# Moving the low half of the first key-weight piece from VectorE to GpSimd in the attention prologue, with the weight-split semaphore counts renumbered, and building the octal packing table later in the sparse FFN

A Trainium2 kernel in raw Bass, reviewed for correctness before it was run.

## The reference

~~~python
import numpy as np
import jax
import jax.numpy as jnp
def _softmax(x, axis=-1):
    return jax.nn.softmax(x, axis=axis)
def _gelu(x):
    return jax.nn.gelu(x, approximate=True)
def _silu(x):
    return jax.nn.silu(x)
def _sigmoid(x):
    return jax.nn.sigmoid(x)
def _layernorm(x, axis=-1, eps=1e-05):
    m = jnp.mean(x, axis=axis, keepdims=True)
    v = jnp.var(x, axis=axis, keepdims=True)
    return (x - m) / jnp.sqrt(v + eps)
def _scatter_add(tgt, idx, src, axis=0):
    return tgt.at[idx].add(src)
def _segment_sum(src, seg, n):
    return jax.ops.segment_sum(src, seg, n)
kernel_name = 'mk_flamingo_gated_d1_seqx_r4_3a1bd9'
def setup_inputs(seed: int=0):
    np.random.seed(seed)
    _w = jnp.asarray
    def _rec_inputs():
        import jax
        import jax.numpy as jnp
        _rk = jax.random.key(seed)
        x = 0.002226 + 0.9996 * jax.random.normal(jax.random.fold_in(_rk, 1), (16, 256, 256), jnp.float32)
        _lenS = 256 - jax.random.randint(jax.random.fold_in(_rk, 7), (16,), 0, max(1, 256 // 4) + 1, jnp.int32)
        _lenS2 = 77 - jax.random.randint(jax.random.fold_in(_rk, 8), (16,), 0, max(1, 77 // 4) + 1, jnp.int32)
        _ctx_1024P = jax.random.normal(jax.random.fold_in(_rk, 11), (16, 16, 256), jnp.float32)
        _ctx_1024c = jax.random.dirichlet(jax.random.fold_in(_rk, 511), 0.3 * jnp.ones((16,), jnp.float32), (16, 77))
        _ctx_1024t = jnp.einsum('bsk,bkd->bsd', _ctx_1024c, _ctx_1024P)
        _ctx_1024t = _ctx_1024t * jax.lax.rsqrt(jnp.mean(jnp.square(_ctx_1024t)) + 1e-12) * 0.953939
        ctx_1024 = -0.000125008 + 0.999885 * (_ctx_1024t + 0.3 * jax.random.normal(jax.random.fold_in(_rk, 611), (16, 77, 256), jnp.float32))
        _g = jax.random.normal(jax.random.fold_in(_rk, 9001), (2, 1), jnp.float32)
        _g = jnp.sign(_g) * jnp.maximum(jnp.abs(_g), 1.0) + (_g == 0) * 1.0
        g_xattn = _g[0]
        g_ffn = _g[1]
        return (x, ctx_1024, g_xattn, g_ffn)
    x, ctx_1024, g_xattn, g_ffn = _rec_inputs()
    def _L0_xattn_setup():
        import jax, jax.numpy as jnp
        import numpy as np
        B, M, N, DIM, DH, H = (8, 1024, 64, 256, 128, 8)
        INNER = DH * H
        EPS = 1e-05
        def _layernorm(x, g, b):
            mu = jnp.mean(x, axis=-1, keepdims=True)
            var = jnp.var(x, axis=-1, keepdims=True)
            return (x - mu) * jax.lax.rsqrt(var + EPS) * g + b
        key = jax.random.key(seed)
        ks = jax.random.split(key, 8)
        sd = 0.02
        return {'x': jax.random.normal(ks[0], (B, M, DIM), jnp.float32), 'latents': jax.random.normal(ks[1], (B, N, DIM), jnp.float32), 'gamma_media': jnp.ones((DIM,), jnp.float32), 'beta_media': jnp.zeros((DIM,), jnp.float32), 'gamma_lat': jnp.ones((DIM,), jnp.float32), 'beta_lat': jnp.zeros((DIM,), jnp.float32), 'Wq': jax.random.normal(ks[2], (DIM, INNER), jnp.float32) * sd, 'bq': jnp.zeros((INNER,), jnp.float32), 'Wkv': jax.random.normal(ks[3], (DIM, 2 * INNER), jnp.float32) * sd, 'bkv': jnp.zeros((2 * INNER,), jnp.float32), 'Wo': jax.random.normal(ks[4], (INNER, DIM), jnp.float32) * sd, 'bo': jnp.zeros((DIM,), jnp.float32)}
    _L0_xattn_all = _L0_xattn_setup()
    _L0_xattn_in = {k: v for k, v in _L0_xattn_all.items() if k in ('gamma_media', 'beta_media', 'gamma_lat', 'beta_lat', 'Wq', 'bq', 'Wkv', 'bkv', 'Wo', 'bo')}
    del _L0_xattn_all
    def _L0_ffn_setup():
        import jax, jax.numpy as jnp
        import numpy as np
        B, S, H = (2, 1024, 256)
        I = 128
        E = 8
        TOPK = 2
        NGROUP = 2
        TOPK_GROUP = 1
        ROUTED_SCALE = 1.0
        def _silu(x):
            return x * jax.nn.sigmoid(x)
        key = jax.random.key(seed)
        ks = jax.random.split(key, 9)
        def w(k, shape, s=0.05):
            return jax.random.normal(k, shape, dtype=jnp.float32) * s
        return {'hidden_states': jax.random.normal(ks[0], (B, S, H), dtype=jnp.float32), 'router_weight': w(ks[1], (E, H)), 'correction_bias': w(ks[2], (E,)), 'w_gate': w(ks[3], (E, H, I)), 'w_up': w(ks[4], (E, H, I)), 'w_down': w(ks[5], (E, I, H)), 'sw_gate': w(ks[6], (H, I)), 'sw_up': w(ks[7], (H, I)), 'sw_down': w(ks[8], (I, H))}
    _L0_ffn_all = _L0_ffn_setup()
    _L0_ffn_in = {k: v for k, v in _L0_ffn_all.items() if k in ('router_weight', 'correction_bias', 'w_gate', 'w_up', 'w_down', 'sw_gate', 'sw_up', 'sw_down')}
    del _L0_ffn_all
    return {'x': x, 'ctx_1024': ctx_1024, 'g_xattn': g_xattn, 'g_ffn': g_ffn, 'L0_xattn_gamma_media': _L0_xattn_in['gamma_media'], 'L0_xattn_beta_media': _L0_xattn_in['beta_media'], 'L0_xattn_gamma_lat': _L0_xattn_in['gamma_lat'], 'L0_xattn_beta_lat': _L0_xattn_in['beta_lat'], 'L0_xattn_Wq': _L0_xattn_in['Wq'], 'L0_xattn_bq': _L0_xattn_in['bq'], 'L0_xattn_Wkv': _L0_xattn_in['Wkv'], 'L0_xattn_bkv': _L0_xattn_in['bkv'], 'L0_xattn_Wo': _L0_xattn_in['Wo'], 'L0_xattn_bo': _L0_xattn_in['bo'], 'L0_ffn_router_weight': _L0_ffn_in['router_weight'], 'L0_ffn_correction_bias': _L0_ffn_in['correction_bias'], 'L0_ffn_w_gate': _L0_ffn_in['w_gate'], 'L0_ffn_w_up': _L0_ffn_in['w_up'], 'L0_ffn_w_down': _L0_ffn_in['w_down'], 'L0_ffn_sw_gate': _L0_ffn_in['sw_gate'], 'L0_ffn_sw_up': _L0_ffn_in['sw_up'], 'L0_ffn_sw_down': _L0_ffn_in['sw_down']}
def reference(x, ctx_1024, g_xattn, g_ffn, L0_xattn_gamma_media, L0_xattn_beta_media, L0_xattn_gamma_lat, L0_xattn_beta_lat, L0_xattn_Wq, L0_xattn_bq, L0_xattn_Wkv, L0_xattn_bkv, L0_xattn_Wo, L0_xattn_bo, L0_ffn_router_weight, L0_ffn_correction_bias, L0_ffn_w_gate, L0_ffn_w_up, L0_ffn_w_down, L0_ffn_sw_gate, L0_ffn_sw_up, L0_ffn_sw_down):
    import jax
    import jax.numpy as jnp
    def _L0_xattn_ref(x, latents, gamma_media, beta_media, gamma_lat, beta_lat, Wq, bq, Wkv, bkv, Wo, bo):
        import jax, jax.numpy as jnp
        import numpy as np
        B, M, N, DIM, DH, H = (8, 1024, 64, 256, 128, 8)
        INNER = DH * H
        EPS = 1e-05
        def _layernorm(x, g, b):
            mu = jnp.mean(x, axis=-1, keepdims=True)
            var = jnp.var(x, axis=-1, keepdims=True)
            return (x - mu) * jax.lax.rsqrt(var + EPS) * g + b
        b = x.shape[0]
        xn = _layernorm(x, gamma_media, beta_media)
        ln = _layernorm(latents, gamma_lat, beta_lat)
        q = ln @ Wq + bq
        kv_input = jnp.concatenate([xn, ln], axis=1)
        kv = kv_input @ Wkv + bkv
        k, v = jnp.split(kv, 2, axis=-1)
        def to_heads(t):
            return t.reshape(b, t.shape[1], H, DH).transpose(0, 2, 1, 3)
        q, k, v = (to_heads(q), to_heads(k), to_heads(v))
        q = q * DH ** (-0.5)
        sim = jnp.einsum('bhid,bhjd->bhij', q, k)
        attn = jax.nn.softmax(sim, axis=-1)
        out = jnp.einsum('bhij,bhjd->bhid', attn, v)
        out = out.transpose(0, 2, 1, 3).reshape(b, -1, INNER)
        return out @ Wo + bo
    def _L0_ffn_ref(hidden_states, router_weight, correction_bias, w_gate, w_up, w_down, sw_gate, sw_up, sw_down):
        import jax, jax.numpy as jnp
        import numpy as np
        B, S, H = (2, 1024, 256)
        I = 128
        E = 8
        TOPK = 2
        NGROUP = 2
        TOPK_GROUP = 1
        ROUTED_SCALE = 1.0
        def _silu(x):
            return x * jax.nn.sigmoid(x)
        b, s, h = hidden_states.shape
        x = hidden_states.reshape(-1, h)
        logits = x @ router_weight.T
        scores = jax.nn.sigmoid(logits)
        scores_for_choice = scores + correction_bias[None, :]
        e_per_g = E // NGROUP
        group_scores = jax.lax.top_k(scores_for_choice.reshape(-1, NGROUP, e_per_g), 2)[0].sum(-1)
        group_idx = jax.lax.top_k(group_scores, TOPK_GROUP)[1]
        group_mask = jax.nn.one_hot(group_idx, NGROUP, dtype=scores.dtype).sum(1)
        score_mask = jnp.repeat(group_mask, e_per_g, axis=1)
        masked = jnp.where(score_mask > 0, scores_for_choice, 0.0)
        topk_idx = jax.lax.top_k(masked, TOPK)[1]
        topk_w = jnp.take_along_axis(scores, topk_idx, axis=1)
        topk_w = topk_w / (topk_w.sum(-1, keepdims=True) + 1e-20)
        topk_w = topk_w * ROUTED_SCALE
        comb = (jax.nn.one_hot(topk_idx, E, dtype=x.dtype) * topk_w[..., None]).sum(1)
        g = jnp.einsum('th,ehi->tei', x, w_gate)
        u = jnp.einsum('th,ehi->tei', x, w_up)
        y = jnp.einsum('tei,eih->teh', _silu(g) * u, w_down)
        routed = jnp.einsum('teh,te->th', y, comb).reshape(b, s, h)
        shared = _silu(hidden_states @ sw_gate) * (hidden_states @ sw_up) @ sw_down
        return routed + shared
    x = x + jnp.tanh(g_xattn[0]) * _L0_xattn_ref(ctx_1024, _layernorm(x, axis=-1), L0_xattn_gamma_media, L0_xattn_beta_media, L0_xattn_gamma_lat, L0_xattn_beta_lat, L0_xattn_Wq, L0_xattn_bq, L0_xattn_Wkv, L0_xattn_bkv, L0_xattn_Wo, L0_xattn_bo)
    x = x + jnp.tanh(g_ffn[0]) * _L0_ffn_ref(_layernorm(x, axis=-1), L0_ffn_router_weight, L0_ffn_correction_bias, L0_ffn_w_gate, L0_ffn_w_up, L0_ffn_w_down, L0_ffn_sw_gate, L0_ffn_sw_up, L0_ffn_sw_down)
    return x
_drawn_inputs = setup_inputs
def setup_inputs(seed=0):
    import zlib
    import numpy as np
    out = dict(_drawn_inputs(seed))
    spreads = {'L0_xattn_gamma_media': (1.0, 0.6),
     'L0_xattn_beta_media': (0.0, 0.799),
     'L0_xattn_gamma_lat': (1.0, 0.6),
     'L0_xattn_beta_lat': (0.0, 0.358),
     'L0_xattn_bq': (0.0, 2.0),
     'L0_xattn_bkv': (0.0, 0.1),
     'L0_xattn_bo': (0.0, 0.1)}
    factors = {'L0_xattn_Wq': 8.0}
    for name, (base, spread) in spreads.items():
        noise = np.random.default_rng([zlib.crc32(name.encode()), seed]).standard_normal(out[name].shape)
        drawn = base * np.exp(spread * noise) if base else spread * noise
        out[name] = jnp.asarray(drawn.astype(out[name].dtype))
    for name, factor in factors.items():
        out[name] = (out[name] * factor).astype(out[name].dtype)
    return out
~~~

## The kernel before

This version passed the check below.

Parts that the change does not touch are left out, as marked.

~~~python
from contextlib import ExitStack
import concourse.bass as bass
from concourse import mybir
F32 = mybir.dt.float32
F32R = mybir.dt.float32r
ALU = mybir.AluOpType
ACT = mybir.ActivationFunctionType
AX = mybir.AxisListType
P = 128
EPS = 1e-5
BATCH, TOK, DIM = 16, 256, 256
MEDIA = 77
HEADS, DH = 8, 128
INNER = HEADS * DH
KEYS = TOK + MEDIA
KPAD = KEYS + 1
FC = DIM // P
TT = TOK // P
STEPS = BATCH * HEADS
VGROUPS = 6
VG_AT = {7: 0, 0: 1, 1: 2, 2: 3, 3: 4, 4: 5}
SCALE = float(DH) ** -0.5
EXP, I = 8, 128
RAW = 3 * FC * INNER + HEADS * DIM
RAW_DMAS = 8
TILES = BATCH * TT
RANKS = 2
SH = 2 * I
GUW = FC * EXP * 2 * I
ROWS = BATCH * TOK
REGION = P + ROWS
HDR = 4
ROW1 = HDR + DIM
PAIR = 2 * ROW1
FAR = 100000
ROUTED = BATCH - 3
SLOT = RANKS * EXP
EARLY = 9
INFO = 6
# ... lines 40 to 46 left out
def attention(nc, t, x_all, ident, raw, load_ffn, k):
    with ExitStack() as ctx:
        def sb(name, shape, dt=F32):
            return ctx.enter_context(nc.sbuf_tensor(name, shape, dt))
        def ps(name, shape):
            return ctx.enter_context(nc.psum_tensor(name, shape, F32))
        def sem(name):
            return ctx.enter_context(nc.semaphore(name))
        QO, KVO, OO = 0, FC * INNER, 3 * FC * INNER
        WN = OO + HEADS * DIM
        w_hi, w_lo = k.w_hi, k.w_lo
        def wide(w, n):
            if n == 0:
                return w[:, QO:KVO].rearrange("p (c n) -> p c n", c=FC)
            if n == 3:
                return w[:, OO:WN].rearrange("p (c n) -> p c n", c=HEADS)
            return w[:, KVO:OO].rearrange("p (c n) -> p c n", c=FC)[:, :, (n - 1) * INNER:n * INNER]
        PIECES = ((1, 0), (0, 0), (2, 0), (2, 1), (0, 1), (1, 1), (3, 0), (3, 1))
        HI_AT = {0: (6,), 1: (7,)}
        DVE_LO = (0, 1, 4)
        POOL_LO, POOL_LO_AT = (2, 3, 5, 6, 7), {0: (5,), 1: (6,), 2: (7,)}
        def piece(w, n):
            which, half = PIECES[n]
            if which == 3:
                return wide(w, 3)[:, half * 4:half * 4 + 4, :]
            return wide(w, which)[:, :, half * 512:half * 512 + 512]
        def wq(w, c, h):
            return wide(w, 0)[:, c, h * DH:(h + 1) * DH]
        def wk(w, c, h):
            return wide(w, 1)[:, c, h * DH:(h + 1) * DH]
        def wv(w, c, half):
            return wide(w, 2)[:, c, half * 512:(half + 1) * 512]
        def wo(w, h):
            return wide(w, 3)[:, h, :]
        VR = 4 * FC + 3 * HEADS
# ... lines 82 to 164 left out
        bias_ready, half_ready = sem("bias_ready"), sem("half_ready")
        whi_ready, wlo_ready, wlo_pool = sem("whi_ready"), sem("wlo_ready"), sem("wlo_pool")
        stats_ready, rstd_ready, rstd_step, z_ready = sem("stats_ready"), sem("rstd_ready"), sem("rstd_step"), sem("z_ready")
        bn_ready, bn2_ready, mv2_ready = sem("bn_ready"), sem("bn2_ready"), sem("mv2_ready")
# ... lines 169 to 188 left out
        JUDGED, COMPARED, ORDERED, PAIRED = 10, 6, 12, 4
# ... lines 190 to 197 left out
        SQUARE = [P, TT, EXP, EXP]
        base_by_rank = k.base[:, :].rearrange("p (k e) -> p k e", k=RANKS)
        LOOP0 = 4
        block = ctx.enter_context(nc.Block())
        @block.sync
        def _(sp):
# ... lines 204 to 224 left out
            sp.dma_start(x_all[:, 2 * TT:, :], x_tiles[:, 2 * TT:, :]).then_inc(x_in[2], 16)
            sp.wait_ge(wlo_ready, len(DVE_LO))
            sp.wait_ge(wlo_pool, len(POOL_LO))
            load_ffn(sp)
            sp.wait_ge(z_ready, 3 * 2)
# ... lines 230 to 247 left out
        def _(pool):
# ... lines 249 to 256 left out
            pool.wait_ge(id_ready, 1)
            pool.affine_select(out=ident[:, :], in_=ident[:, :], compare_op=ALU.not_equal, fill=1.0, base=0,
                               pattern=[[-1, P]], channel_multiplier=1).then_inc(id_ready, 1)
            def reciprocal_deviations(b):
                wide, r, back, shift = (rs[:, n, :] for n in range(4))
# ... lines 262 to 272 left out
            def masks_made():
# ... lines 274 to 277 left out
                for square in (k.before, k.sooner):
                    pool.affine_select(out=square[:, :, :], in_=square[:, :, :], compare_op=ALU.is_gt, fill=0.0, base=0,
                                       pattern=[[1, EXP], [-1, EXP]], channel_multiplier=0).then_inc(masks, 1)
                pool.affine_select(out=tri[:, :], in_=tri[:, :], compare_op=ALU.is_gt, fill=0.0, base=0,
                                   pattern=[[1, P]], channel_multiplier=-1).then_inc(masks, 1)
            def order_made():
                pool.wait_ge(masks, 6)
# ... lines 285 to 288 left out
            def starts_made():
                pool.iota(start_i[:, 0:EXP], pattern=[[REGION, EXP]], base=P, channel_multiplier=0).then_inc(masks, 1)
                pool.iota(start_i[:, EXP:EXP + TT], pattern=[[P, TT]], base=0, channel_multiplier=1).then_inc(masks, 1)
                pool.memset(one[:, :], 1.0).then_inc(masks, 1)
            def deviations2(b):
# ... lines 294 to 385 left out
            def empty_made():
                pool.wait_ge(wlo_ready, len(DVE_LO))
                pool.wait_ge(wlo_pool, len(POOL_LO))
                pool.memset(rowz[:, :, :], 0.0).then_inc(empty_ready, 1)
                pool.wait_ge(empty_ready, 1)
                pool.memset(rowz[:, 0, 2:HDR], float(FAR)).then_inc(empty_ready, 1)
            def split_ffn_lo(n):
                pool.wait_ge(fhi_ready, n + 1)
                pool.tensor_tensor(k.early(n, "lo"), k.early(n, "raw"), k.early(n, "hi").bitcast(F32), ALU.subtract).then_inc(flo_ready, 1)
            def split_lo(n):
                pool.wait_ge(whi_ready, n + 1)
                pool.tensor_tensor(piece(w_lo, n), piece(raw, n), piece(w_hi, n).bitcast(F32),
                                   ALU.subtract).then_inc(wlo_pool, 1)
            reciprocal_deviations(0)
            split_lo(2)
            split_lo(3)
            for h in range(HEADS):
                step(0, h)
                for n in POOL_LO_AT.get(h, ()):
                    split_lo(n)
                if h == 4:
                    masks_made()
                if h == 5:
                    order_made()
                if h == 6:
                    starts_made()
            empty_made()
# ... lines 413 to 427 left out
        def _(act):
# ... lines 429 to 525 left out
            def normalise2(b):
                if isinstance(b, int) and b == 1:
                    act.wait_ge(wlo_ready, len(DVE_LO))
                    act.wait_ge(wlo_pool, len(POOL_LO))
                act.wait_ge(shift2_ready, b)
                _wait(act, zcopied, b - 1)
# ... lines 532 to 606 left out
        def _(dve):
# ... lines 608 to 652 left out
            def consts_made():
# ... lines 654 to 656 left out
                for n in range(RANKS):
                    dve.tensor_copy(k.base0[:, n * EXP:(n + 1) * EXP], start_i[:, 0:EXP]).then_inc(consts, 1)
                    dve.tensor_copy(k.base[:, n * EXP:(n + 1) * EXP], start_i[:, 0:EXP]).then_inc(consts, 1)
                dve.tensor_copy(info[:, :, 2], start_i[:, EXP:EXP + TT]).then_inc(consts, 1)
                dve.wait_ge(rw_ready, 1)
# ... lines 662 to 706 left out
            def selected(b):
                _wait(dve, paired, PAIRED * (b - 3) + 2)
                dve.wait_ge(judged, JUDGED * (b - 2) + 9)
                dve.tensor_scalar(sel2[:, :, :], rank2[:, :, :], float(RANKS) - 0.5, None, ALU.is_lt).then_inc(judged, 1)
            def orders(b):
                _wait(dve, paired, PAIRED * (b - 3))
# ... lines 713 to 724 left out
            def places(b):
# ... lines 726 to 730 left out
                dve.wait_ge(ordered, r0 + 5)
                dve.tensor_tensor(k.base[:, :], ps_s[1][:, TT * SLOT:(TT + 1) * SLOT], k.base[:, :], ALU.add).then_inc(ordered, 1)
            def weights2(b):
                _wait(dve, info_copied, b - 3)
# ... lines 735 to 749 left out
            def next_rows(b):
                dve.wait_ge(info_copied, b - 2)
                dve.wait_ge(ordered, ORDERED * (b - 3) + 11)
                dve.tensor_scalar(info[:, :, 2], info[:, :, 2], float(TOK), None, ALU.add).then_inc(ordered, 1)
            def step(b, h):
                s = HEADS * b + h
# ... lines 756 to 812 left out
                if h == 6 and second:
                    compare_all(b, ALU.is_equal, EXP)
                if h == 7 and second:
                    selected(b)
# ... lines 817 to 866 left out
            def first_tokens_lo():
                dve.wait_ge(first_hi, 3)
                dve.tensor_tensor(ln_lo[:, 0, :], lnf[:, 0, :], ln_hi[:, 0, :].bitcast(F32), ALU.subtract).then_inc(first_hi, 1)
                dve.wait_ge(lnhi_ready, 1)
                dve.tensor_tensor(ln_lo[:, 1, :], lnf[:, 1, :], ln_hi[:, 1, :].bitcast(F32), ALU.subtract).then_inc(lnlo_ready, FC)
            def split_lo(n):
                dve.wait_ge(whi_ready, n + 1)
                dve.scalar_tensor_tensor(out=piece(w_lo, n), in0=piece(raw, n), scalar=SCALE if PIECES[n][0] == 0 else 1.0,
                                         in1=piece(w_hi, n).bitcast(F32), op0=ALU.mult,
                                         op1=ALU.subtract).then_inc(wlo_ready, 1)
            first_normalise()
            first_tokens()
            split_lo(0)
            first_tokens_lo()
            split_lo(1)
            k_part(0, 0, 0)
            q_part(0, 0, 0)
            split_lo(4)
            v_piece(0, 0)
            for h in range(HEADS):
                step(0, h)
                if h == 0:
                    dve.wait_ge(tg_ready, 1)
                    dve.tensor_scalar(tgbo[:, :], bo[:, :], tg[:, 0:1], None, ALU.mult).then_inc(tg_ready, 1)
            for b in range(1, LOOP0):
# ... lines 892 to 914 left out
        def _(pe):
# ... lines 916 to 926 left out
                elif bank is ps_v:
                    pe.wait_ge(tok_scaled, 2 * FC * b + 2)
                for i in range(TT):
                    pe.transpose(bank[:, i * P:(i + 1) * P], z[:, i, c * P:(c + 1) * P], ident[:, :])
                pe.transpose(bank[:, TOK:KEYS], z[0:MEDIA, 2, c * P:(c + 1) * P], ident[0:MEDIA, 0:MEDIA])\
                  .then_inc(tok_turned, 1)
            def project_qk(u, h, b):
                pe.wait_ge(lnlo_ready, FC * (b + 1))
                _wait(pe, qklo_ready, 2 * u - 1)
                product(ps_k[:, 0:KPAD], [(wk(w_hi, c, h), wk(w_lo, c, h), ln_hi[:, c, :], ln_lo[:, c, :])
                                          for c in range(FC)]).then_inc(qk_projected, 1)
                if isinstance(u, int) and u == 0:
                    pe.wait_ge(wlo_ready, 2)
                _wait(pe, qklo_ready, 2 * u)
                _wait(pe, olo_ready, u - 3)
                product(ps_qa[:, 0:TOK], [(wq(w_hi, c, h), wq(w_lo, c, h), ln_hi[:, c, 0:TOK], ln_lo[:, c, 0:TOK])
                                          for c in range(FC)]).then_inc(qk_projected, 1)
            def project_v(b, g):
                half, j = divmod(g, 3)
                if g == 0:
                    pe.wait_ge(tok_scaled, 2 * FC * (b + 1))
                else:
                    pe.wait_ge(vlo_ready, VGROUPS * b + g)
                j0, j1 = (j * P, (j + 1) * P) if j < 2 else (TOK, KEYS)
                product(ps_v[0:j1 - j0, :], [(ln_hi[:, c, j0:j1], ln_lo[:, c, j0:j1], wv(w_hi, c, half), wv(w_lo, c, half))
                                             for c in range(FC)]).then_inc(v_projected, 1)
            def project_out(b, h):
                s = HEADS * b + h
                hh = (h - 3) % HEADS
                par = (h - 3) % 2
                if isinstance(s, int) and s in (3, 7):
                    pe.wait_ge(wlo_pool, {3: 4, 7: 5}[s])
                pe.wait_ge(olo_ready, s - 2)
                if hh == 0:
                    _wait(pe, x2_ready, b)
                for i in range(TT):
                    for n, (a, m) in enumerate(((o_hi, w_hi), (o_hi, w_lo), (o_lo, w_hi))):
                        mm = pe.matmul(ps_y[:, i * DIM:(i + 1) * DIM], a[:, par, i * P:(i + 1) * P], wo(m, hh),
                                       start=hh == 0 and i == 0 and n == 0, stop=hh == HEADS - 1 and n == 2,
                                       skip_group_check=True)
                mm.then_inc(projected, 1)
            def attend(b, h):
                s = HEADS * b + h
                hh = (h - 2) % HEADS
# ... lines 971 to 1015 left out
            def step(b, h):
                s = HEADS * b + h
                if _live(s, STEPS):
                    pe.wait_ge(qklo_ready, 2 * (s + 1))
                    for i in range(TT):
                        _wait(pe, exp_ready, 2 * s - 1 + i)
                        if i == 1 and h == 0 and _live(b - 2, ROUTED):
                            pe.wait_ge(x2lo_ready, b - 1)
                        if i == 1 and h == 1 and _live(b - 2, ROUTED):
                            pe.wait_ge(logits2, b - 1)
                        if i == 1 and h == 2 and _live(b - 3, ROUTED):
                            pe.wait_ge(ordered, ORDERED * (b - 3) + 6)
                        product(ps_s[i][:, 0:KPAD], [(q_hi[:, h % 2, i * P:(i + 1) * P], q_lo[:, h % 2, i * P:(i + 1) * P],
                                                      k_hi[:, h % 2, :], k_lo[:, h % 2, :])]).then_inc(scored, 1)
                if isinstance(s, int) and s == 3:
                    pe.wait_ge(wlo_pool, 3)
                    pe.wait_ge(wlo_ready, 3)
                if _live(s + 1, STEPS):
                    project_qk(s + 1, (h + 1) % HEADS, b + 1 if h == HEADS - 1 else b)
                if _live(s - 1, STEPS):
                    if isinstance(s, int) and s == 1:
                        pe.wait_ge(const_ready, 2)
                    pe.wait_ge(norm0_ready, s)
                    pe.wait_ge(norm1_ready, s)
                    _wait(pe, ptlo_ready, s - 1)
                    for j in range(3):
                        j0, j1 = (j * P, (j + 1) * P) if j < 2 else (TOK, KEYS)
                        for i in range(TT):
                            mm = pe.transpose(ps_t[0:j1 - j0, j * TOK + i * P:j * TOK + (i + 1) * P],
                                              prob[:, (h - 1) % 2, i, j0:j1], ident[:, :])
                    mm.then_inc(p_turned, 1)
                if h == 7 and _live(b - 1, ROUTED):
                    turn2(b, s)
                if h == 0 and _live(b - 2, ROUTED):
                    route2(b, s)
                if h == 1 and _live(b - 3, ROUTED):
                    count2(b, s)
                bv = b + 1 if h == 7 else b
                if isinstance(b, int) and b == 0 and h == 2:
                    pe.wait_ge(wlo_pool, 2)
                if h in VG_AT and _live(bv, BATCH):
                    project_v(bv, VG_AT[h])
                if h == 5 and _live(b + 1, BATCH):
                    turn_tokens(b + 1, 0)
                last = isinstance(s, int) and s - 2 == STEPS - 1
                if last:
                    attend(b, h)
                if _live(s - 3, STEPS):
                    project_out(b, h)
                if _live(s - 2, STEPS) and not last:
                    attend(b, h)
                if h == 5 and _live(b + 1, BATCH):
# ... lines 1068 to 1075 left out
                x_hi, x_lo = k.near_slot(k.w_hi, d), k.near_slot(k.w_lo, d)
                for which in range(2):
                    cols = slice(which * I, (which + 1) * I)
                    mm = product(k.ps_g[:, d, which * TOK:(which + 1) * TOK], [
                        (k.weights("sh", "hi")[:, c, cols], k.weights("sh", "lo")[:, c, cols],
                         x_hi[:, c * TOK:(c + 1) * TOK], x_lo[:, c * TOK:(c + 1) * TOK]) for c in range(FC)])
                mm.then_inc(k.gu_done, 1)
            pe.wait_ge(id_ready, 2)
            pe.wait_ge(rows_in, 16 * 6)
            pe.transpose(ps_y[:, 0:VR], vec_rows[:, :], ident[0:VR, 0:VR]).then_inc(rows_turned, 1)
            for c, bank in enumerate((ps_v, ps_k)):
                turn_tokens(0, c, bank)
            pe.wait_ge(wlo_ready, 1)
            project_qk(0, 0, 0)
            pe.wait_ge(wlo_pool, 1)
            project_v(0, 0)
            for h in range(HEADS):
                step(0, h)
            for b in range(1, LOOP0):
                for h in range(HEADS):
                    step(b, h)
            with pe.Fori(LOOP0, ROUTED + 1) as b:
                for h in range(HEADS):
                    step(b, h)
            for b in range(ROUTED + 1, BATCH):
                for h in range(HEADS):
                    step(b, h)
# ... lines 1103 to 1106 left out
def sparse_ffn(nc, t, x_all, ident, k):
    with ExitStack() as ctx:
        def sb(name, shape, dt=F32):
            return ctx.enter_context(nc.sbuf_tensor(name, shape, dt))
        def ps(name, shape):
            return ctx.enter_context(nc.psum_tensor(name, shape, F32))
        def sem(name):
            return ctx.enter_context(nc.semaphore(name))
        DUOS = TILES // TT
        LATE = DUOS - ROUTED
        CHUNK = TT * LATE
        LATE0 = TT * ROUTED
        XTILES = TILES + EXP - 3
        XDUOS = RANKS * XTILES // TT
        UNITS = DUOS + XDUOS
        HALF = P // RANKS
        PACK = 8
        PACKS = HALF // PACK
        NB, NX, NY, NR, NR_OWN = 28, 16, 7, 6, 5
        NU = NB // TT
        SPLIT = (16, 21)
        KEEP = 4
        KEPT_FROM = (0, XTILES // TT)
        OUT_AT = {2: (0, 1), 3: (2, 3, 4, 5), 4: (6, 7, 8, 9),
                  18: (36,), 20: (37, 38), 21: (39, 40, 41, 42), 22: (43, 44, 45)}
        FAR_SLOTS = 3
        FIRST = SPLIT[0]
# ... lines 1134 to 1139 left out
        var_e = sb("var_e", [P, TT])
        tri_r, ones_r, base, infos = k.tri_r, k.ones_r, k.base, k.infos
        row_id = sb("row_id", [P, TILES], mybir.dt.int32)
        late = sb("late", [P, CHUNK, PAIR])
# ... lines 1144 to 1188 left out
        diag = k.w_hi[:, 3840:3840 + P]
        octal = k.spare[:, 1024:1152].rearrange("p (m n) -> p m n", n=PACK)
        pack_f = sb("pack_f", [P, RANKS * PACKS])
        pack_r = sb("pack_r", [P, RANKS * PACKS], F32R)
        which_r = sb("which_r", [P, 1], F32R)
        tab_row = sb("tab_row", [1, P + RANKS * PACKS], mybir.dt.int32)
        first_half = sb("first_half", [P, 1])
        nfull = sb("nfull", [P, EXP])
# ... lines 1197 to 1206 left out
        which_full = sb("which_full", [P, 1], F32R)
        tab_full = sb("tab_full", [1, RANKS * PACKS + P], mybir.dt.int32)
        skip = k.spare[:, 1152:1280]
        to_row = sb("to_row", [P, RANKS * XTILES], mybir.dt.int32)
# ... lines 1211 to 1232 left out
        sent_late = [sem(f"f_sent_late{n}") for n in range(RANKS)]
        octal_set = sem("f_octal")
        full = sem("f_full")
        tab, facts_ready, turned_tab, tab_ready, skip_ready = sem("f_tab"), sem("f_facts"), sem("f_turned_tab"), sem("f_tab_ready"), sem("f_skip")
# ... lines 1237 to 1241 left out
        ROUTE = 30
        ORDER = list(range(DUOS))
        UNIT = {d: g for g, d in enumerate(ORDER)}
        SENT = [d for d in ORDER if d < ROUTED]
        DOWN = (2, 0, 1, 3)
        DOWN_AT = {12: 0, 13: 1, 14: 2, 16: 3}
        FULL_AT, FULL_READ_AT = 4, 4
        FULL_MADE, FULL_TURNED, FULL_READ = 18, 19, 20
        COUNT_AT, TABLE_AT, READ_AT = 7, 11, 12
        STEPS_AT = {1: (0, 0, 3), 2: (1, 1, 2), 3: (1, 1, 2), 4: (1, 0, 0), 5: (2, 2, 2), 6: (2, 2, 2), 7: (2, 2, 1), 8: (2, 2, 2), 9: (2, 2, 2), 10: (2, 2, 1)}
# ... lines 1252 to 1304 left out
        def _(sp):
            def start_of(tile):
                rank_no, j = divmod(tile, XTILES)
                if tile < FIRST:
                    at = RANKS * PACKS + tile
                    return sp.value_load(tab_full[0:1, at:at + 1], min_val=0, max_val=EXP * REGION - P)
                return sp.value_load(tab_row[0:1, rank_no * HALF + j:rank_no * HALF + j + 1], min_val=0, max_val=EXP * REGION - P)
# ... lines 1312 to 1358 left out
        def _(pool):
            pool.memset(mhalf[:, :], -0.5).then_inc(consts, 1)
            pool.memset(eps[:, :], EPS).then_inc(consts, 1)
            pool.wait_ge(consts, 2)
            pool.tensor_tensor(var_e[:, :], k.mv2[:, :, 1], eps[:, :], ALU.add).then_inc(var_ready, 1)
            pool.wait_ge(var_ready, 1)
            pool.tensor_tensor(k.rstd[:, TILES - TT:], var_e[:, :], mhalf[:, :], ALU.pow).then_inc(var_ready, 1)
            pool.memset(resid[:, :, DIM:], 0.0).then_inc(pads, 1)
            pool.memset(yout[:, :, DIM:], 0.0).then_inc(pads, 1)
            pool.memset(late[:, :, ROW1 + DIM:], 0.0).then_inc(pads, 1)
            pool.iota(row_id[:, :], pattern=[[P, TILES]], base=0, channel_multiplier=1).then_inc(masks, 1)
            pool.iota(iota_i[:, 0:ROWS // P], pattern=[[P, ROWS // P]], base=0, channel_multiplier=0).then_inc(masks, 1)
            pool.iota(iota_i[:, 32:32 + EXP], pattern=[[REGION, EXP]], base=0, channel_multiplier=0).then_inc(masks, 1)
            pool.iota(iota_i[:, 40:40 + EXP], pattern=[[1, EXP]], base=0, channel_multiplier=0).then_inc(masks, 1)
            pool.iota(iota_i[:, 48:49], pattern=[[1, 1]], base=0, channel_multiplier=1).then_inc(masks, 1)
            for n in range(PACK):
                pool.memset(octal[:, :, n], float(8 ** n)).then_inc(octal_set, 1)
            pool.wait_ge(octal_set, PACK)
            pool.affine_select(out=octal[:, :, :], in_=octal[:, :, :], compare_op=ALU.is_equal, fill=0.0, base=0,
                               pattern=[[-PACK, RANKS * PACKS], [-1, PACK]], channel_multiplier=1).then_inc(octal_set, 1)
            pool.wait_ge(masks, 5)
            pool.tensor_copy(infos[:, LATE0:, 2], row_id[:, LATE0:]).then_inc(late_placed, 1)
            pool.tensor_copy(thr[:, :], iota_i[:, 0:ROWS // P]).then_inc(tab, 1)
            pool.tensor_copy(region0[:, :], iota_i[:, 32:32 + EXP]).then_inc(tab, 1)
            pool.tensor_copy(facts[:, 1, :], iota_i[:, 40:40 + EXP]).then_inc(tab, 1)
            pool.tensor_copy(part_no[:, :], iota_i[:, 48:49]).then_inc(tab, 1)
            def send(r):
                d = SENT[r]
                if r == 0:
                    pool.wait_ge(pads, 3)
                    pool.wait_ge(to_r_ready, 1)
                pool.wait_ge(resid_ready, UNIT[d] + 1)
                for i in range(TT):
                    tile = TT * d + i
                    pool.indirect_dma_start(k.d0[:, :], bass.IndirectOffsetOnAxis(ap=to_r[:, tile:tile + 1], axis=0),
                                            resid_slot(r)[:, i, :], None, bounds_check=2 * EXP * REGION - 1,
                                            oob_is_err=False).then_inc(sent[r % NR], 16)
            def head_late():
                pool.wait_ge(route, ROUTE)
                pool.wait_ge(late_placed, 1)
                pool.wait_ge(zlate_ready, CHUNK)
                pool.tensor_copy(late[:, :, 0:HDR], infos[:, LATE0:TILES, 0:HDR]).then_inc(late_placed, 1)
                pool.wait_ge(late_placed, 2)
            def send_late(n, tiles):
                region, limit, width = ((pairs[0], EXP * REGION - 1, PAIR), (k.d1[:, :], 2 * EXP * REGION - 1, ROW1))[n]
                for j in tiles:
                    if n == 0:
                        pool.wait_ge(resid_ready, UNIT[ROUTED + j // TT] + 1)
                    pool.indirect_dma_start(region, bass.IndirectOffsetOnAxis(ap=to_late[:, j, n:n + 1], axis=0), late[:, j, 0:width],
                                            None, bounds_check=limit, oob_is_err=False).then_inc(sent_late[n], 16)
            for r in range(ROUTED):
                send(r)
            head_late()
            send_late(0, range(CHUNK))
            send_late(1, range(CHUNK))
            def send_row(tile):
                rank_no = tile // XTILES
                region, limit, width = ((k.d1, 2 * EXP * REGION - 1, ROW1), (out, ROWS - 1, DIM))[rank_no]
                pool.wait_ge(e_to, tile + 1)
                pool.wait_ge(e_y, tile + 1)
                if waits_for_sum(tile // TT):
                    rows, gone = stash[:, stash_slot(tile), 0:width], stash_sent
                else:
                    y = out_slot(tile)[0]
                    rows, gone = yout[:, y, 0:width], y_sent[y]
# ... lines 1424 to 1522 left out
        def _(dve):
# ... lines 1524 to 1542 left out
            def residual(g):
# ... lines 1544 to 1554 left out
                dve.scalar_tensor_tensor(out=rows,
                                         in0=ps_o[:, g % 2, :].rearrange("p (i d) -> p i d", i=TT), scalar=tgf[:, 0:1],
                                         in1=x_all[:, TT * d:TT * d + TT, :], op0=ALU.mult, op1=ALU.add).then_inc(resid_ready, 1)
            def split_lo(n):
                dve.wait_ge(whi_ready, n + 1)
                dve.tensor_tensor(down_weights(n, "lo"), down_weights(n, "raw"), down_weights(n, "hi").bitcast(F32),
# ... lines 1561 to 1567 left out
            def routing():
# ... lines 1569 to 1596 left out
                def r_compare():
# ... lines 1598 to 1600 left out
                    dve.tensor_tensor(both[:, :, :, 0:EXP], other, own, ALU.is_gt).then_inc(route, 1)
                    dve.tensor_tensor(both[:, :, :, EXP:], other, own, ALU.is_equal).then_inc(route, 1)
                def r_ties():
                    dve.wait_ge(route, r0 + 11)
# ... lines 1605 to 1610 left out
                def r_selected():
                    dve.wait_ge(route, r0 + 13)
                    dve.tensor_scalar(sel[:, :, :], rank[:, :, :], float(RANKS) - 0.5, None, ALU.is_lt).then_inc(route, 1)
                def r_partner():
                    dve.wait_ge(route, r0 + 14)
# ... lines 1616 to 1645 left out
                def r_place():
                    dve.wait_ge(counted, 1)
                    dve.wait_ge(route, r0 + 23)
                    dve.tensor_tensor(place[:, :, :, :], ps_c[:, 0:CHUNK * SLOT].rearrange("p (i k e) -> p i k e", i=CHUNK, k=RANKS),
                                      base[:, :].rearrange("p (k e) -> p k e", k=RANKS).unsqueeze(1)
                                      .to_broadcast([P, CHUNK, RANKS, EXP]), ALU.add).then_inc(route, 1)
                    dve.wait_ge(route, r0 + 24)
                    dve.tensor_tensor(base[:, :], ps_c[:, CHUNK * SLOT:(CHUNK + 1) * SLOT], base[:, :], ALU.add).then_inc(route, 1)
                def r_own_place():
                    dve.wait_ge(route, r0 + 25)
# ... lines 1656 to 1666 left out
            def full_steps():
                def f_numbers():
                    dve.wait_ge(tab, 4)
                    dve.scalar_tensor_tensor(out=nfull[:, :], in0=base[:, 0:EXP], scalar=0.5 - P, in1=k.base0[:, 0:EXP], op0=ALU.add,
                                             op1=ALU.subtract).then_inc(full, 1)
                def f_over():
# ... lines 1673 to 1685 left out
                def f_jin():
                    dve.wait_ge(full, 5)
                    dve.tensor_scalar(jfull[:, :], cfull[:, :], -1.0, part_no[:, 0:1], ALU.mult, ALU.add).then_inc(full, 1)
                    dve.tensor_scalar(room[:, :], cfull[:, :], -1.0, float(FIRST), ALU.mult, ALU.add).then_inc(full, 1)
                def f_below():
                    dve.wait_ge(full, 7)
                    dve.tensor_tensor(bfull[:, :], jfull[:, :], tfull[:, :], ALU.is_lt).then_inc(full, 1)
                    dve.tensor_scalar(sfull[:, :], jfull[:, :], float(P), float(P), ALU.mult, ALU.add).then_inc(full, 1)
                    dve.tensor_tensor(gone[:, :], room[:, :], tfull[:, :], ALU.min).then_inc(full, 1)
                def f_mine():
# ... lines 1696 to 1701 left out
                def f_own():
                    dve.wait_ge(full, 13)
                    dve.tensor_tensor(own_full[:, 0, :], sfull[:, :], bfull[:, :], ALU.mult).then_inc(full, 1)
                    dve.tensor_tensor(own_full[:, 1, :], facts[:, 1, :], bfull[:, :], ALU.mult).then_inc(full, 1)
                    dve.tensor_scalar(past[:, :], gone[:, :], float(P), float(P), ALU.mult, ALU.add).then_inc(full, 1)
                def f_table():
                    dve.wait_ge(full, 16)
# ... lines 1709 to 1713 left out
            def read_full():
                dve.wait_ge(full, FULL_TURNED)
                dve.tensor_copy(tab_full[:, :], ps_h[0:1, 0:RANKS * PACKS + P]).then_inc(full, 1)
            def table_steps():
                def t_numbers():
                    for n in range(RANKS):
                        part = slice(n * HALF, (n + 1) * HALF)
                        dve.wait_ge(route, ROUTE)
                        dve.tensor_tensor(n8[part, :], base[part, n * EXP:(n + 1) * EXP], k.base0[part, n * EXP:(n + 1) * EXP],
                                          ALU.subtract).then_inc(tab, 1)
                def t_over():
# ... lines 1725 to 1743 left out
                def t_below():
                    dve.wait_ge(tab, 7 + 8)
                    dve.tensor_tensor(below[:, :], jin[:, :], nt[:, :], ALU.is_lt).then_inc(tab, 1)
                    dve.scalar_tensor_tensor(out=natural[:, :], in0=jin[:, :], scalar=float(P), in1=past[:, :], op0=ALU.mult,
                                             op1=ALU.add).then_inc(tab, 1)
                def t_mine():
# ... lines 1750 to 1769 left out
            def read_table():
                dve.wait_ge(turned_tab, 1)
                dve.tensor_copy(tab_row[:, :], ps_c[0:1, 256:256 + P + RANKS * PACKS]).then_inc(tab_ready, 1)
                dve.tensor_scalar(skip[:, :], ps_c[:, 0:P], part_no[:, 0:1], float(FAR), ALU.is_gt, ALU.mult).then_inc(skip_ready, 1)
            def constants():
                dve.wait_ge(tab, 4)
                dve.tensor_scalar(first_half[:, :], part_no[:, :], HALF - 0.5, None, ALU.is_lt).then_inc(tab, 1)
                dve.wait_ge(tab, 5)
                dve.tensor_scalar(in_half[:, :], first_half[:, :], float(HALF - FIRST), float(-HALF), ALU.mult, ALU.add).then_inc(tab, 1)
                dve.wait_ge(tab, 6)
                dve.tensor_tensor(tile_no[:, :], part_no[:, :], in_half[:, :], ALU.add).then_inc(tab, 1)
                dve.wait_ge(octal_set, PACK + 1)
                dve.tensor_reduce(pack_f[:, :], octal[:, :, :], AX.X, ALU.add).then_inc(octal_set, 1)
                dve.wait_ge(octal_set, PACK + 2)
                dve.tensor_copy(pack_r[:, :], pack_f[:, :]).then_inc(octal_set, 1)
            dve.tensor_scalar(to_r[:, 0:LATE0], infos[:, 0:LATE0, 4], 2.0, 1.0, ALU.mult, ALU.add).then_inc(to_r_ready, 1)
            hidden(0)
# ... lines 1787 to 1846 left out
        def _(pe):
# ... lines 1848 to 1902 left out
            def turn_full():
                pe.wait_ge(full, FULL_MADE)
                pe.wait_ge(octal_set, PACK + 3)
                pe.matmul(ps_h[0:1, 0:RANKS * PACKS], which_full[:, :], pack_r[:, :], start=True, stop=True)
                pe.transpose(ps_h[0:1, RANKS * PACKS:RANKS * PACKS + P], table_full[:, 0:1], ident[:, :]).then_inc(full, 1)
            def turn_table():
                pe.wait_ge(route, 25)
                pe.wait_ge(facts_ready, 3)
                pe.wait_ge(octal_set, PACK + 3)
                pe.matmul(ps_c[:, 0:P], ones_r[:, :], diag[:, :], start=True, stop=True)
                pe.transpose(ps_c[0:1, 256:256 + P], table[:, 0:1], ident[:, :])
# ... lines 1914 to 2017 left out
def build(nc, t):
    with ExitStack() as ctx:
        def sb(name, shape, dt=F32):
            return ctx.enter_context(nc.sbuf_tensor(name, shape, dt))
# ... lines 2022 to 2025 left out
        k.raw_in = ctx.enter_context(nc.semaphore("raw_in"))
        k.gu_done = ctx.enter_context(nc.semaphore("f_gu_done"))
        k.ps_g = ctx.enter_context(nc.psum_tensor("ps_g", [P, 2, 512], F32))
# ... lines 2029 to 2043 left out
        k.turned = nc.dram_tensor("rows_turned", [2, ROUTED, P, TT * DIM], F32, kind="Internal").ap()
        k.kept_in = [ctx.enter_context(nc.semaphore(f"kept_in{s}")) for s in range(3)]
        k.near_slot = lambda w, s: w[:, INNER * 2 + s * TT * DIM:INNER * 2 + (s + 1) * TT * DIM]
        k.far_slot = lambda w, s: w[:, INNER * 6 + s * TT * DIM:INNER * 6 + (s + 1) * TT * DIM]
        k.d0 = nc.dram_tensor("by_first", [2 * EXP * REGION, ROW1], F32, kind="Internal").ap()
        k.d1 = nc.dram_tensor("by_second", [2 * EXP * REGION, ROW1], F32, kind="Internal").ap()
# ... lines 2050 to 2075 left out
_INS = ['x', 'ctx_1024', 'g_xattn', 'g_ffn', 'L0_xattn_gamma_media', 'L0_xattn_beta_media', 'L0_xattn_gamma_lat',
# ... lines 2077 to 2079 left out
def kernel(**inputs):
# ... lines 2081 to 2086 left out
    for name in _INS:
        a = _np.ascontiguousarray(inputs[name])
        arrays[f"in_{name}_dram"] = a
        t[name] = nc.dram_tensor(f"in_{name}_dram", a.shape, _mybir.dt.from_np(a.dtype), kind="ExternalInput").ap()
    t["out"] = nc.dram_tensor("out_0_dram", (BATCH, TOK, DIM), F32, kind="ExternalOutput").ap()
# ... lines 2092 to 2095 left out
~~~

## The change

The low part of weight piece 0 (first half of the K projection) is now computed on the Pool engine before its other pieces. This takes one large subtract off the VectorE's path to the first projection. `DVE_LO`, `POOL_LO` and the TensorE's waits on `wlo_ready` and `wlo_pool` are renumbered to match. In the sparse FFN, the octal table's memsets and select move behind the first `send`, so the first scatter leaves sooner.

~~~diff
--- before.py
+++ after.py
@@ -62,10 +62,10 @@
                 return w[:, OO:WN].rearrange("p (c n) -> p c n", c=HEADS)
             return w[:, KVO:OO].rearrange("p (c n) -> p c n", c=FC)[:, :, (n - 1) * INNER:n * INNER]
         PIECES = ((1, 0), (0, 0), (2, 0), (2, 1), (0, 1), (1, 1), (3, 0), (3, 1))
         HI_AT = {0: (6,), 1: (7,)}
-        DVE_LO = (0, 1, 4)
-        POOL_LO, POOL_LO_AT = (2, 3, 5, 6, 7), {0: (5,), 1: (6,), 2: (7,)}
+        DVE_LO = (1, 4)
+        POOL_LO, POOL_LO_AT = (0, 2, 3, 5, 6, 7), {0: (5,), 1: (6,), 2: (7,)}
         def piece(w, n):
             which, half = PIECES[n]
             if which == 3:
                 return wide(w, 3)[:, half * 4:half * 4 + 4, :]
@@ -396,8 +396,9 @@
                 pool.wait_ge(whi_ready, n + 1)
                 pool.tensor_tensor(piece(w_lo, n), piece(raw, n), piece(w_hi, n).bitcast(F32),
                                    ALU.subtract).then_inc(wlo_pool, 1)
             reciprocal_deviations(0)
+            split_lo(0)
             split_lo(2)
             split_lo(3)
             for h in range(HEADS):
                 step(0, h)
@@ -875,9 +876,8 @@
                                          in1=piece(w_hi, n).bitcast(F32), op0=ALU.mult,
                                          op1=ALU.subtract).then_inc(wlo_ready, 1)
             first_normalise()
             first_tokens()
-            split_lo(0)
             first_tokens_lo()
             split_lo(1)
             k_part(0, 0, 0)
             q_part(0, 0, 0)
@@ -935,9 +935,9 @@
                 _wait(pe, qklo_ready, 2 * u - 1)
                 product(ps_k[:, 0:KPAD], [(wk(w_hi, c, h), wk(w_lo, c, h), ln_hi[:, c, :], ln_lo[:, c, :])
                                           for c in range(FC)]).then_inc(qk_projected, 1)
                 if isinstance(u, int) and u == 0:
-                    pe.wait_ge(wlo_ready, 2)
+                    pe.wait_ge(wlo_pool, 1)
                 _wait(pe, qklo_ready, 2 * u)
                 _wait(pe, olo_ready, u - 3)
                 product(ps_qa[:, 0:TOK], [(wq(w_hi, c, h), wq(w_lo, c, h), ln_hi[:, c, 0:TOK], ln_lo[:, c, 0:TOK])
                                           for c in range(FC)]).then_inc(qk_projected, 1)
@@ -954,9 +954,9 @@
                 s = HEADS * b + h
                 hh = (h - 3) % HEADS
                 par = (h - 3) % 2
                 if isinstance(s, int) and s in (3, 7):
-                    pe.wait_ge(wlo_pool, {3: 4, 7: 5}[s])
+                    pe.wait_ge(wlo_pool, {3: 5, 7: 6}[s])
                 pe.wait_ge(olo_ready, s - 2)
                 if hh == 0:
                     _wait(pe, x2_ready, b)
                 for i in range(TT):
@@ -1027,10 +1027,10 @@
                             pe.wait_ge(ordered, ORDERED * (b - 3) + 6)
                         product(ps_s[i][:, 0:KPAD], [(q_hi[:, h % 2, i * P:(i + 1) * P], q_lo[:, h % 2, i * P:(i + 1) * P],
                                                       k_hi[:, h % 2, :], k_lo[:, h % 2, :])]).then_inc(scored, 1)
                 if isinstance(s, int) and s == 3:
-                    pe.wait_ge(wlo_pool, 3)
-                    pe.wait_ge(wlo_ready, 3)
+                    pe.wait_ge(wlo_pool, 4)
+                    pe.wait_ge(wlo_ready, 2)
                 if _live(s + 1, STEPS):
                     project_qk(s + 1, (h + 1) % HEADS, b + 1 if h == HEADS - 1 else b)
                 if _live(s - 1, STEPS):
                     if isinstance(s, int) and s == 1:
@@ -1051,9 +1051,9 @@
                 if h == 1 and _live(b - 3, ROUTED):
                     count2(b, s)
                 bv = b + 1 if h == 7 else b
                 if isinstance(b, int) and b == 0 and h == 2:
-                    pe.wait_ge(wlo_pool, 2)
+                    pe.wait_ge(wlo_pool, 3)
                 if h in VG_AT and _live(bv, BATCH):
                     project_v(bv, VG_AT[h])
                 if h == 5 and _live(b + 1, BATCH):
                     turn_tokens(b + 1, 0)
@@ -1084,11 +1084,11 @@
             pe.wait_ge(rows_in, 16 * 6)
             pe.transpose(ps_y[:, 0:VR], vec_rows[:, :], ident[0:VR, 0:VR]).then_inc(rows_turned, 1)
             for c, bank in enumerate((ps_v, ps_k)):
                 turn_tokens(0, c, bank)
-            pe.wait_ge(wlo_ready, 1)
+            pe.wait_ge(wlo_pool, 1)
             project_qk(0, 0, 0)
-            pe.wait_ge(wlo_pool, 1)
+            pe.wait_ge(wlo_pool, 2)
             project_v(0, 0)
             for h in range(HEADS):
                 step(0, h)
             for b in range(1, LOOP0):
@@ -1370,19 +1370,20 @@
             pool.iota(iota_i[:, 0:ROWS // P], pattern=[[P, ROWS // P]], base=0, channel_multiplier=0).then_inc(masks, 1)
             pool.iota(iota_i[:, 32:32 + EXP], pattern=[[REGION, EXP]], base=0, channel_multiplier=0).then_inc(masks, 1)
             pool.iota(iota_i[:, 40:40 + EXP], pattern=[[1, EXP]], base=0, channel_multiplier=0).then_inc(masks, 1)
             pool.iota(iota_i[:, 48:49], pattern=[[1, 1]], base=0, channel_multiplier=1).then_inc(masks, 1)
-            for n in range(PACK):
-                pool.memset(octal[:, :, n], float(8 ** n)).then_inc(octal_set, 1)
-            pool.wait_ge(octal_set, PACK)
-            pool.affine_select(out=octal[:, :, :], in_=octal[:, :, :], compare_op=ALU.is_equal, fill=0.0, base=0,
-                               pattern=[[-PACK, RANKS * PACKS], [-1, PACK]], channel_multiplier=1).then_inc(octal_set, 1)
             pool.wait_ge(masks, 5)
             pool.tensor_copy(infos[:, LATE0:, 2], row_id[:, LATE0:]).then_inc(late_placed, 1)
             pool.tensor_copy(thr[:, :], iota_i[:, 0:ROWS // P]).then_inc(tab, 1)
             pool.tensor_copy(region0[:, :], iota_i[:, 32:32 + EXP]).then_inc(tab, 1)
             pool.tensor_copy(facts[:, 1, :], iota_i[:, 40:40 + EXP]).then_inc(tab, 1)
             pool.tensor_copy(part_no[:, :], iota_i[:, 48:49]).then_inc(tab, 1)
+            def octal_made():
+                for n in range(PACK):
+                    pool.memset(octal[:, :, n], float(8 ** n)).then_inc(octal_set, 1)
+                pool.wait_ge(octal_set, PACK)
+                pool.affine_select(out=octal[:, :, :], in_=octal[:, :, :], compare_op=ALU.is_equal, fill=0.0, base=0,
+                                   pattern=[[-PACK, RANKS * PACKS], [-1, PACK]], channel_multiplier=1).then_inc(octal_set, 1)
             def send(r):
                 d = SENT[r]
                 if r == 0:
                     pool.wait_ge(pads, 3)
@@ -1407,8 +1408,10 @@
                     pool.indirect_dma_start(region, bass.IndirectOffsetOnAxis(ap=to_late[:, j, n:n + 1], axis=0), late[:, j, 0:width],
                                             None, bounds_check=limit, oob_is_err=False).then_inc(sent_late[n], 16)
             for r in range(ROUTED):
                 send(r)
+                if r == 0:
+                    octal_made()
             head_late()
             send_late(0, range(CHUNK))
             send_late(1, range(CHUNK))
             def send_row(tile):
~~~

## The check

The check is the build for the chip, then a run in the instruction-level simulator with its race detector on. The run must end, and the outputs must be finite and agree with the reference within bounds. The ways it can end:

A. it passes
B. a data race: two accesses to the same memory (SBUF, PSUM or DRAM) that nothing orders, a PSUM bank conflict among them
C. a semaphore race: a wait that different increments can meet, or an increment or clear that is not ordered with a wait and can change what the wait sees
D. deadlock or hang: instructions wait on each other for ever, whether the build finds the cycle, the simulator stops, or the run times out
E. NaN or inf turns up in an output or on the way
F. wrong values: finite, but they differ from the reference by more than the check allows
G. a read of memory that was never written or still holds another tile's data, or an access out of bounds
H. the build refuses the kernel: no space, an operand or instruction that the hardware rules do not allow, or a check of the builder such as low-precision accumulation
I. the chip stops the program with an error

## The review, before the run

**Who produces what now.**
- VectorE runs `split_lo(1)` then `split_lo(4)`. So `wlo_ready` is 1 after Q half 0 and 2 after Q half 1.
- Pool runs 0, 2, 3, then 5, 6, 7 inside steps 0 to 2. So `wlo_pool` is 1 for K half 0, 2 for V half 0, 3 for V half 1, 4 for K half 1, 5 for O first half and 6 for O second half.

**PE waits against that table.**
- Before `project_qk(0, 0, 0)`: `wlo_pool` 1 is K half 0. Correct.
- Before `project_v(0, 0)`: `wlo_pool` 2 is V half 0. Correct.
- `h == 2`: `wlo_pool` 3 covers group 3, V half 1. Correct.
- `s == 3`: `wlo_pool` 4 and `wlo_ready` 2 cover K and Q half 1 for head 4. Correct.
- `project_out`: `{3: 5, 7: 6}` covers pieces 6 and 7. Correct.
- Inside `project_qk` at `u == 0`, between the K and Q products: `pe.wait_ge(wlo_ready, 2)` became `pe.wait_ge(wlo_pool, 1)`. The Q product reads `wq(w_lo, c, 0)`, which lies in piece 1. Piece 1 is still written by VectorE and signalled on `wlo_ready`. The matching wait would be `wlo_ready` 1. The new wait repeats one that the PE has already passed.

**Does anything else order that read?**
- `_wait(pe, qklo_ready, 2 * u)` and `_wait(pe, olo_ready, u - 3)` ask for 0 and -3 at `u == 0`, so they hold nothing.
- `lnlo_ready` reaches FC at the last instruction of `first_tokens_lo()`. VectorE issues `split_lo(1)` after that, so this edge points the wrong way.
- `wlo_pool` 1 comes from Pool's `split_lo(0)`, which waits only for `whi_ready` 1 and has no shown dependence on VectorE's piece 1.
- The PE's first wait on `wlo_ready` is now at `s == 3`.

So the VectorE write of `piece(w_lo, 1)` and the PE read of the same SBUF bytes have no happens-before edge. Any ordering of `w_hi` piece 1 through VectorE's `wait_ge(whi_ready, 2)` is lost as well.

**Timing.** `split_lo(1)` covers 2 x 512 fp32 elements per partition, over 1 µs at one element per cycle on a 0.96 GHz engine. It can start only after the subtract that raises `lnlo_ready`, and only once `whi_ready` is 2. If `product` forms three terms per chunk, as `project_out` does, the K product is six matmuls of 334 columns, a similar length. The two may overlap or fall in either order. If the PE reads first, `w_lo` is unwritten. If VectorE finishes first, the numbers are right but the accesses are still unordered for the race detector. Heads 1 to 3 are covered, because `qklo_ready` at `u >= 1` needs VectorE's `k_part`, which follows `split_lo(1)`.

**Other areas.**
- Arithmetic of piece 0: VectorE used scalar 1.0 for K, and Pool computes `raw - hi`. Identical. Q pieces need `SCALE` and stay on VectorE.
- `load_ffn`, `empty_made` and `normalise2` wait for `len(DVE_LO)` = 2 and `len(POOL_LO)` = 6, which match the increments. `raw` is not overwritten early.
- Pool's `split_lo(0)` waits only for `whi_ready` 1, and later Pool pieces already used this path. No new cycle is visible there.
- `wlo_pool` has only Pool increments and `wlo_ready` only VectorE's. No semaphore race.
- Octal: the count still runs PACK, then PACK + 1 on the select, then VectorE's two. The table is still complete before `constants()` reads it.
- Octal order: Pool now reaches the memsets only after `send(0)`, which waits for `resid_ready` 1. If VectorE called `constants()` before its first `residual`, that would deadlock. The call is in lines not shown, so this risk remains, but the attention block runs earlier.

The least trusted place is the `u == 0` wait in `project_qk`. The likely report is a race on `w_lo` between VectorE and the PE; an unwritten read is the alternative if the PE arrives first.

A 4%, B 74%, C 2%, D 6%, E 6%, F 2%, G 5%, H 1%, I 0%.

Forecast: B.

## The result

The version failed with a data race.

~~~text
RaceCondition: Single-core race (core 0)
READ(w_hi) without proper synchronization with prior op WRITE(w_hi) which is Activation instruction #16, but this READ is only synchronized with Activation instructions through #15.
Prior Instruction I-784 : ACT Activation wait:S[w_in1]>=16 out=[dt.float32r@w_hi_set:[[8192, 128], [1024, 2], [1, 512]]] in=[dt.float32@raw_set:[[8192, 128], [1024, 2], [1, 512]], 0, 0.08838834764831845, 0] func=ActivationFunctionType.Copy  update:S[whi_ready]++1
Current Instruction I-3999 :  PE Matmult wait:S[wlo_pool]>=1 out=[dt.float32@ps_qa_set:[[512, 128], [1, 256]]] in=[dt.float32r@ln_hi_set:[[668, 128], [1, 256]], dt.float32r@w_hi_set:[[8192, 128], [1, 128]]] start_tensor_calc=True stop_tensor_calc=False tile_size=(128, 128) tile_position=(0, 0) 
Prior Instruction Traceback:
  File 
~~~

## The repair

A later version passed the same check. Against the failing version:

~~~diff
--- before.py
+++ after.py
@@ -930,19 +930,19 @@
                     pe.transpose(bank[:, i * P:(i + 1) * P], z[:, i, c * P:(c + 1) * P], ident[:, :])
                 pe.transpose(bank[:, TOK:KEYS], z[0:MEDIA, 2, c * P:(c + 1) * P], ident[0:MEDIA, 0:MEDIA])\
                   .then_inc(tok_turned, 1)
             def project_qk(u, h, b):
                 pe.wait_ge(lnlo_ready, FC * (b + 1))
                 _wait(pe, qklo_ready, 2 * u - 1)
                 product(ps_k[:, 0:KPAD], [(wk(w_hi, c, h), wk(w_lo, c, h), ln_hi[:, c, :], ln_lo[:, c, :])
                                           for c in range(FC)]).then_inc(qk_projected, 1)
                 if isinstance(u, int) and u == 0:
-                    pe.wait_ge(wlo_pool, 1)
+                    pe.wait_ge(wlo_ready, 1)
                 _wait(pe, qklo_ready, 2 * u)
                 _wait(pe, olo_ready, u - 3)
                 product(ps_qa[:, 0:TOK], [(wq(w_hi, c, h), wq(w_lo, c, h), ln_hi[:, c, 0:TOK], ln_lo[:, c, 0:TOK])
                                           for c in range(FC)]).then_inc(qk_projected, 1)
             def project_v(b, g):
                 half, j = divmod(g, 3)
                 if g == 0:
                     pe.wait_ge(tok_scaled, 2 * FC * (b + 1))
                 else:
~~~

## Why

**The fault.** In `project_qk`, the wait between the K product and the Q product at `u == 0` changed from `pe.wait_ge(wlo_ready, 2)` to `pe.wait_ge(wlo_pool, 1)`. The Q product reads `wq(w_hi, c, 0)` and `wq(w_lo, c, 0)`. Head 0's columns lie in the first half of the Q weights, which is `PIECES[1]`, that is `(0, 0)`. The piece that moved to Pool was piece 0, a K piece. Piece 1 stayed in `DVE_LO = (1, 4)`, so the new wait names the wrong piece. It also repeats the `pe.wait_ge(wlo_pool, 1)` that stands before `project_qk(0, 0, 0)`.

**What the old wait carried.** VectorE ran `split_lo(0)` and then `split_lo(1)`, so `wlo_ready` 2 meant that piece 1 was split. `split_lo(1)` itself begins with `dve.wait_ge(whi_ready, n + 1)`, which is `whi_ready` 2. One wait on the PE therefore ordered two writers: VectorE's write of `w_lo` piece 1 directly, and the Activation engine's write of `w_hi` piece 1 through VectorE. The new wait leads only to Pool's `split_lo(0)`, which waits for `whi_ready` 1.

**How the message follows.** The prior instruction is an Activation Copy into `w_hi` with scale 0.08838834764831845. That is `SCALE` for `DH` 128, so it makes a Q piece. It waits on `w_in1`, and the matmul reads head 0's columns, so the piece is piece 1. The current instruction is a Matmult with `wait:S[wlo_pool]>=1`, output `ps_qa` of 256 columns and `start_tensor_calc=True`: the opening matmul of the Q product at `u == 0`. The PE is ordered after Activation instruction #15, and the write is #16, one step short. The other waits there hold nothing, since at `u == 0` they ask for 0 and -3.

The tool named `w_hi` because that matmul came first. By the code, `w_lo` piece 1 is equally unordered, but the printed message does not report it.

**The repair.** One line changes: `pe.wait_ge(wlo_pool, 1)` becomes `pe.wait_ge(wlo_ready, 1)`. VectorE now runs `split_lo(1)` first among its pieces, so 1 is the renumbered form of the old 2. The edge from Activation through VectorE to the PE is back, for both `w_hi` and `w_lo`. This cures the fault, because the read again follows both writes.

**Lines with no part in it.** The repair keeps every other renumbered wait, the move of `split_lo(0)` to Pool and the later `octal_made()`. That version passed, so none of them fails this check.

**Not settled.** The message shows a missing order, not wrong bytes. The tool lists the `w_hi` write as the prior operation; whether the PE's read could come before either write in time is not shown. Which path gave the PE its ordering through #15 is not shown either; some lines of the Activation engine's code are left out.

## On a chip

It could do harm on a chip: the Trainium skill's architecture page says that engines run in parallel, ordered only by semaphores, and calls unsynchronised access to the same memory a real hazard. A PE that arrives early would use unwritten or stale weight bytes in the Q projection of batch 0, head 0, with no error raised by the code. How often that would happen on silicon is not shown.

## The review in hindsight

The review was right, in both cause and letter. The deciding step was to ask which piece each PE wait must cover instead of whether the numbers had been shifted consistently: "The Q product reads `wq(w_lo, c, 0)`, which lies in piece 1. Piece 1 is still written by VectorE and signalled on `wlo_ready`." It then closed the other routes: the two `_wait` calls that hold nothing at `u == 0`, the `lnlo_ready` edge that comes before `split_lo(1)`, and Pool's independence of piece 1. It also gave the correct wait, `wlo_ready` 1, which is the repair.

One detail was off. It forecast the report as a race on `w_lo` between VectorE and the PE, while the tool named `w_hi` and the Activation engine. The review had that second half in one sentence, "Any ordering of `w_hi` piece 1 through VectorE's `wait_ge(whi_ready, 2)` is lost as well", but did not put it first.

Its remaining doubt about a deadlock from the moved octal code was closed by the later passing version, which keeps that move.

## What to carry to other kernels

When work moves from one engine to another and its semaphore counts are renumbered, write for each wait the exact bytes read next and the engine that still writes them; a wait next to a moved piece may guard a piece that did not move. A wait can also carry a second edge through its producer, as `wlo_ready` carried the Activation engine's write of `w_hi`, so replacing it can drop the order with two writers. A wait that repeats one already passed on the same engine, with no clear or decrement between, orders nothing new and deserves a second look.
